# A change to a kernel

A Trainium2 kernel in raw Bass. Each change is traced through the code before it is run; then its result is given, and at the end why.

## The inputs

From the reference program:

~~~python
kernel_name = 'mk_vit_tower_d2_tok_img768_r4_90d567'
~~~

The reference program's inputs, by name, type and shape:

~~~text
x: float32 [64, 3, 224, 224]
L0_tok_W: float32 [192, 768]
L0_tok_b: float32 [192]
L0_tok_class_token: float32 [1, 192]
L0_tok_pos_embed: float32 [197, 192]
L0_attn_proj_w: float32 [192, 192]
L0_attn_proj_b: float32 [192]
L0_ffn_w_fc: float32 [768, 192]
L0_ffn_b_fc: float32 [768]
L0_ffn_w_proj: float32 [192, 768]
L0_ffn_b_proj: float32 [192]
L0_ffn_alpha_e: float32 [3]
L0_ffn_alpha_r: float32 [3]
L1_attn_W_qkv: float32 [192, 2304]
L1_attn_W_0: float32 [768, 192]
L1_ffn_w1: float32 [768, 192]
L1_ffn_b1: float32 [768]
L1_ffn_alpha_w1: float32 [768]
L1_ffn_alpha_a1: float32 [192]
L1_ffn_w2: float32 [192, 768]
L1_ffn_b2: float32 [192]
L1_ffn_alpha_w2: float32 [192]
L1_ffn_alpha_a2: float32 [768]
~~~

## The kernel

This version passes the check below. Parts that the changes do not touch are left out, as marked.

~~~python
from contextlib import ExitStack
import concourse.bass as bass
from concourse import mybir
F32 = mybir.dt.float32
F16 = mybir.dt.float16
BF16 = mybir.dt.bfloat16
ALU = mybir.AluOpType
ACT = mybir.ActivationFunctionType
AX = mybir.AxisListType
P = 128
D = 192
KH = 96
LO = D - P
PATCH_K = 6
SEQ = 197
# ... lines 16 to 18 left out
HID = 768
HC = HID // P
# ... lines 21 to 31 left out
def build(nc, A, out):
    n_img = A["x"].shape[0]
    with ExitStack() as ctx:
        def sb(name, shape, dt=F32):
            return ctx.enter_context(nc.sbuf_tensor(name, shape, dt))
        S = {
# ... lines 38 to 47 left out
            "fc_bias": sb("fc_bias", [P, HC]),
            "fp": sb("fp", [P, 2, HC, D], F16),
            "fp_bias": sb("fp_bias", [P, D]),
            "wqkv": sb("wqkv", [P, 2, 2, 3 * HID], F16),
            "wo": sb("wo", [P, 2, HC, D], F16),
            "q1": sb("q1", [KH, 2, HID], BF16),
            "q2": sb("q2", [P, HC, D], BF16),
            "q1_scale": sb("q1_scale", [P, HC]),
            "q1_bias": sb("q1_bias", [P, HC]),
# ... lines 57 to 71 left out
def normalise_twice(nc, S, dst, j, rows, i, c):
    h, scalars = S["h"], [S[k][0:rows, bass.ds(j, 1)] for k in ("mean", "rstd")]
    nc.vector.tensor_scalar(dst[:, 0:P], h[0:rows, i, c, 0:P], *scalars, ALU.subtract, ALU.mult)
    twice = h[0:rows, i, c, P:D].unsqueeze(1).to_broadcast([rows, 2, LO])
    return nc.vector.tensor_scalar(dst[:, P:2 * P].rearrange("p (a b) -> p a b", a=2), twice, *scalars, ALU.subtract, ALU.mult)
def stage_tools(nc, ctx):
    def sb(name, shape, dt=F32):
        return ctx.enter_context(nc.sbuf_tensor(name, shape, dt))
# ... lines 80 to 84 left out
def embed_patches(nc, A, S, n_img):
    h, BUF, RAW_FROM, RAW_SIZE = S["h"], 4, 16, 48 * 2 * D
    with ExitStack() as ctx:
        sb, ps, sem = stage_tools(nc, ctx)
# ... lines 89 to 109 left out
        r_w2 = raw(P, HC, D)
        a_w1 = raw(KH, HID)
        a_w1c = raw(P, HC)
        a_w2 = raw(P, D)
        r_wo = raw(P, HC, D)
# ... lines 115 to 133 left out
        bank_b = ps("w_bias", [P, HC])
# ... lines 135 to 161 left out
        with nc.Block() as block:
# ... lines 163 to 182 left out
            def _(pool):
# ... lines 184 to 186 left out
                def low_parts(g, b):
                    pool.wait_ge(patch_hi[b], g + 1)
                    p = parts[b]
                    nc.gpsimd.tensor_tensor(p[:, 1, :, 0:SEQ], patches[b][:], p[:, 0, :, 0:SEQ], ALU.subtract).then_inc(patch_split[b], 1)
                rounds(pool, low_parts)
            @block.scalar
            def _(act):
                def copy(dst, src):
                    return nc.scalar.activation(dst, src, ACT.Copy)
# ... lines 196 to 214 left out
            def _(pe):
# ... lines 216 to 224 left out
                def turn_weights():
# ... lines 226 to 232 left out
                    for f in range(HC):
# ... lines 234 to 238 left out
            def _(dve):
# ... lines 240 to 277 left out
                def take_turned_weights():
                    dve.wait_ge(weights_hi, 1)
                    v.tensor_tensor(S["fc"][:, 1], r_fc[:], S["fc"][:, 0], ALU.subtract)
                    dve.wait_ge(turned, 1)
                    for n in range(3):
                        hi, lo = (S["fp"][:, part, 2 * n:2 * n + 2, :] for part in range(2))
                        then(v.tensor_copy(hi, bank_t[n][:]))
                        then(v.tensor_tensor(lo, bank_t[n][:], hi, ALU.subtract))
# ... lines 286 to 302 left out
                def quantised_weights():
                    for k in range(2):
                        then(v.tensor_tensor(r_w1[:, k], r_w1[:, k], a_w1[:], ALU.mult))
                    for k in range(HC):
# ... lines 307 to 310 left out
                def low_weights():
                    dve.wait_ge(weights_hi, 2)
                    v.tensor_tensor(S["wo"][:, 1], r_wo[:], S["wo"][:, 0], ALU.subtract)
                    v.tensor_tensor(S["pw"][:, 1], r_pw[:], S["pw"][:, 0], ALU.subtract)
                    then(v.tensor_tensor(S["wqkv"][:, 1], r_qkv[:], S["wqkv"][:, 0], ALU.subtract))
# ... lines 316 to 320 left out
                v.tensor_tensor(tok_w[:, 1], r_tok[:], tok_w[:, 0], ALU.subtract).then_inc(tok_split, 1)
# ... lines 322 to 326 left out
def norm_tables(nc, sb, sem, S, tag):
# ... lines 328 to 334 left out
    def vector(dve):
# ... lines 336 to 343 left out
        then(v.tensor_tensor(tmp[0][:], st[:, :, 1], st[:, :, 4], ALU.subtract))
# ... lines 345 to 359 left out
def pipeline(eng, turns, order):
    pairs = 2 * turns
# ... lines 362 to 366 left out
    end = turns - (1 + deepest) // 2
# ... lines 368 to 376 left out
def attention_0(nc, S, n_img):
    h, mean, rstd = S["h"], S["mean"], S["rstd"]
    turns = n_img // 4
    SP = SEQ + 1
    SCALE = float(16) ** -0.5
    with ExitStack() as ctx:
        sb, ps, sem = stage_tools(nc, ctx)
# ... lines 384 to 410 left out
        with nc.Block() as block:
            @block.vector
            def _(dve):
                v = nc.vector
                norm_v(dve)
                def normalise(u, b):
                    dve.wait_ge(keys_added[b], u)
                    for m in range(2):
                        i = image(u, b, m)
                        for c in range(2):
                            last = v.tensor_scalar(xn[b][0:ROWS[c], m, c, :], h[0:ROWS[c], i, c, :],
                                                   mean[0:ROWS[c], bass.ds(2 * i + c, 1)], rstd[0:ROWS[c], bass.ds(2 * i + c, 1)],
                                                   ALU.subtract, ALU.mult)
                    last.then_inc(xn_made[b], 1)
                def split_x(u, b):
                    dve.wait_ge(xn_hi[b], u + 1)
                    for c in range(2):
                        last = v.tensor_tensor(xs[b][0:ROWS[c], 1, :, c, :], xn[b][0:ROWS[c], :, c, :],
                                               xs[b][0:ROWS[c], 0, :, c, :], ALU.subtract)
# ... lines 430 to 435 left out
                def split_probabilities(u, b):
# ... lines 437 to 439 left out
                    v.tensor_tensor(prs[b][:, 1, :], pr[b][:], prs[b][:, 0, :], ALU.subtract).then_inc(pr_split[b], 1)
# ... lines 441 to 444 left out
                def split_o(u, b):
                    dve.wait_ge(o_hi[b], u + 1)
                    for m in range(2):
                        own, other = (slice(k * NQ, (k + 1) * NQ) for k in (m, 1 - m))
                        last = v.scalar_tensor_tensor(out=o[b][other, :, m], in0=bank_o[own, 0:D].rearrange("p (r j) -> p j r", j=3),
                                                      scalar=rinv[b][own, 0:1], in1=o[b][own, :, m], op0=ALU.mult, op1=ALU.subtract)
# ... lines 451 to 464 left out
                pipeline(dve, turns, [(finish, -1), (split_o, 0), (maximum, 1), (split_x, 2), (split_probabilities, 1),
                                      (statistics, -1), (take_turned_p, 1), (normalise, 3)])
            @block.gpsimd
            def _(pool):
# ... lines 469 to 481 left out
                pipeline(pool, turns, [(add_keys, 3)])
            @block.scalar
            def _(act):
                norm_s(act)
                def split_x(u, b):
                    act.wait_ge(xn_made[b], u + 1)
                    act.wait_ge(mixed[b], u)
                    for c in range(2):
                        last = nc.scalar.activation(xs[b][0:ROWS[c], 0, :, c, :], xn[b][0:ROWS[c], :, c, :], ACT.Copy)
                    last.then_inc(xn_hi[b], 1)
                def take_turned_x(u, b):
                    act.wait_ge(turned_x[b], u + 1)
                    for part in range(2):
                        last = nc.scalar.activation(xt[b][:, part, :, :, 0:SEQ], bank_x[part][:, :, :, 0:SEQ], ACT.Copy)
                    last.then_inc(xt_taken[b], 1)
                def exponentials(u, b):
                    act.wait_ge(max_made[b], u + 1)
                    nc.scalar.activation(pr[b][:], bank_s[:, 0:NK], ACT.Exp, bias=nmx[b][:, 0:1], scale=SCALE,
                                         accum_out=rsum[b][:, 0:1]).then_inc(exp_made[b], 1)
                    act.wait_ge(exp_made[b], u + 1)
                    nc.scalar.activation(prs[b][:, 0, :], pr[b][:], ACT.Copy).then_inc(pr_hi[b], 1)
                def scale_o(u, b):
                    act.wait_ge(mixed[b], u + 1)
                    act.wait_ge(sum_inverted[b], u + 1)
                    for m in range(2):
                        own = slice(m * NQ, (m + 1) * NQ)
                        last = nc.scalar.activation(o[b][own, :, m], bank_o[own, 0:D].rearrange("p (r j) -> p j r", j=3), ACT.Copy,
                                                    scale=rinv[b][own, 0:1])
                    last.then_inc(o_hi[b], 1)
                pipeline(act, turns, [(scale_o, 0), (split_x, 2), (exponentials, 1), (take_turned_x, 2)])
            @block.tensor
            def _(pe):
                t = nc.tensor
                def turn_x(u, b):
                    pe.wait_ge(xn_split[b], u + 1)
                    pe.wait_ge(xt_taken[1 - b], u + b)
                    for part in range(2):
                        for m in range(2):
                            for c in range(2):
                                for k in range(2):
                                    last = t.transpose(bank_x[part][:, k, m, COLS[c]], xs[b][0:ROWS[c], part, m, c, k * KH:(k + 1) * KH],
                                                       S["ident16"][0:ROWS[c], 0:ROWS[c]])
                    last.then_inc(turned_x[b], 1)
                def score(u, b):
                    pe.wait_ge(xt_taken[b], u + 1)
                    pe.wait_ge(exp_made[1 - b], u + b)
                    for k in range(2):
                        for n, (pa, pb) in enumerate(PARTS):
                            for m in range(2):
                                last = t.matmul(bank_s[m * NQ:(m + 1) * NQ, 0:NK], xt[b][:, pa, k, m, 0:NQ], xt[b][:, pb, k, m, NQ:SEQ],
                                                start=(k == 0 and n == 0), stop=(k == 1 and n == 2))
                    last.then_inc(scored[b], 1)
                def turn_p(u, b):
                    pe.wait_ge(pr_split[b], u + 1)
                    pe.wait_ge(pt_done[1 - b], u + b)
                    for part in range(2):
                        t.transpose(bank_p[0:TAIL, part, P:2 * P], prs[b][:, part, NK1:NK], S["ident16"][:])
                        last = t.transpose(bank_p[NK1:P, part, 0:P], prs[b][:, part, 0:NK1], S["ident16"][:])
                    last.then_inc(turned_p[b], 1)
                def mix(u, b):
                    pe.wait_ge(pt_done[b], u + 1)
                    pe.wait_ge(o_split[1 - b], u + b)
                    for m in range(2):
                        for n, (pa, pb) in enumerate(PARTS):
                            t.matmul(bank_o[m * NQ:(m + 1) * NQ, 0:D], pt[b][0:TAIL, pa, P + m * NQ:P + (m + 1) * NQ],
                                     xs[b][0:TAIL, pb, m, 1, :], start=(n == 0), stop=False)
                        for n, (pa, pb) in enumerate(PARTS):
                            last = t.matmul(bank_o[m * NQ:(m + 1) * NQ, 0:D], pt[b][NK1:P, pa, m * NQ:(m + 1) * NQ],
                                            xs[b][NK1:P, pb, m, 0, :], start=False, stop=(n == 2))
                    last.then_inc(mixed[b], 1)
                def project(u, b):
                    pe.wait_ge(scored[b], 1)
                    pe.wait_ge(o_split[b], u + 1)
                    pe.wait_ge(h_done[1 - b], u + b)
                    for j in range(3):
                        for part in range(2):
                            last = t.matmul(bank_r[:, 0:D], o[b][:, j].rearrange("p m r -> p (m r)"), S["pw"][:, part, j, :],
                                            start=(j == 0 and part == 0), stop=(j == 2 and part == 1))
                    last.then_inc(projected[b], 1)
                pipeline(pe, turns, [(mix, 0), (score, 1), (project, 0), (turn_p, 1), (turn_x, 2)])
def mlp_0(nc, S, n_img):
    h, mean, rstd = S["h"], S["mean"], S["rstd"]
    turns = n_img // 4
    PAIR = 2 * SEQ
    with ExitStack() as ctx:
# ... lines 567 to 573 stand in the diff
        bank_y = [ps(f"m_bank_y{m}", [P, 512]) for m in range(2)]
        two = lambda name: [sem(f"m_{name}{b}") for b in range(2)]
        xn_made, turned, xt_hi, xt_split, made_y, h_done, bias_added = (
            two("xn_made"), two("turned"), two("xt_hi"), two("xt_split"), two("made_y"), two("h_done"), two("bias_added"))
        fc_made, gelu_made, hid_hi, hid_split = sem("m_fc_made"), sem("m_gelu_made"), sem("m_hid_hi"), sem("m_hid_split")
        norm_v, norm_s = norm_tables(nc, sb, sem, S, "n1")
        def image(u, b, m):
            return 4 * u + 2 * b + m
        def chunks_before(u, b):
            return (2 * u + b) * HC
        with nc.Block() as block:
            @block.vector
            def _(dve):
                v = nc.vector
                norm_v(dve)
                def normalise(u, b):
                    for m in range(2):
                        i = image(u, b, m)
                        for c in range(2):
                            last = normalise_twice(nc, S, xn[b][0:ROWS[c], m, c], 2 * i + c, ROWS[c], i, c)
                    last.then_inc(xn_made[b], 1)
                def split_x(u, b):
                    dve.wait_ge(xt_hi[b], u + 1)
                    v.tensor_tensor(xt[b][:, 2, :], bank_x[0][:, 0:PAIR], xt[b][:, 0, :], ALU.subtract)
                    last = v.tensor_tensor(xt[b][LO:P, 1, :], bank_x[1][LO:P, 0:PAIR], xt[b][LO:P, 1, :], ALU.subtract)
                    last.then_inc(xt_split[b], 1)
# ... lines 600 to 609 stand in the diff
                    dve.wait_ge(bias_added[b], u + 1)
                    for m in range(2):
                        i = image(u, b, m)
                        for c in range(2):
                            last = v.tensor_tensor(h[0:ROWS[c], i, c, :], bank_y[m][0:ROWS[c], c * D:(c + 1) * D],
                                                   h[0:ROWS[c], i, c, :], ALU.add)
                    last.then_inc(h_done[b], 1)
                    dve.wait_ge(h_done[b], u + 1)
                    for m in range(2):
                        i = image(u, b, m)
                        for c in range(2):
                            v.bn_stats(S["stats"][0:ROWS[c], 2 * i + c, :], h[0:ROWS[c], i, c, :])
                pipeline(dve, turns, [(normalise, 2), (split_hidden, 1), (split_x, 2), (finish, 0)])
            @block.gpsimd
            def _(pool):
                def add_bias(u, b):
                    pool.wait_ge(xn_made[b], u + 1)
                    for m in range(2):
                        i = image(u, b, m)
                        for c in range(2):
                            last = nc.gpsimd.tensor_tensor(h[0:ROWS[c], i, c, :], h[0:ROWS[c], i, c, :],
                                                           S["fp_bias"][0:ROWS[c], :], ALU.add)
                    last.then_inc(bias_added[b], 1)
                pipeline(pool, turns, [(add_bias, 2)])
            @block.scalar
            def _(act):
                norm_s(act)
                def split_x(u, b):
                    act.wait_ge(turned[b], u + 1)
# ... lines 639 to 655 stand in the diff
                def turn_x(u, b):
                    pe.wait_ge(xn_made[b], u + 1)
                    pe.wait_ge(xt_split[1 - b], u + b)
                    for m in range(2):
                        for c in range(2):
                            lo, x = m * SEQ + c * P, xn[b][0:ROWS[c], m, c, :]
                            t.transpose(bank_x[0][:, lo:lo + ROWS[c]], x[:, 0:P], S["ident"][0:ROWS[c], 0:ROWS[c]])
                            last = t.transpose(bank_x[1][:, lo:lo + ROWS[c]], x[:, P:2 * P], S["ident"][0:ROWS[c], 0:ROWS[c]])
                    last.then_inc(turned[b], 1)
                def up(u, b):
                    pe.wait_ge(xt_split[b], u + 1)
                    for f in range(HC):
                        n = chunks_before(u, b) + f
                        if not (isinstance(n, int) and n < 4):
                            pe.wait_ge(gelu_made, n - 3)
                        for j, (w, x) in enumerate(stacked_products(S["fc"], xt[b])):
                            last = t.matmul(bank_h[(2 * b + f) % 4][:, 0:PAIR], w[:, f * P:(f + 1) * P], x,
                                            start=(j == 0), stop=(j == 4))
                        last.then_inc(fc_made, 1)
                def down(u, b):
                    pe.wait_ge(hid_split, chunks_before(u, b) + HC)
                    pe.wait_ge(h_done[1 - b], u + b)
                    for m in range(2):
                        for c in range(2):
                            lo = m * SEQ + c * P
                            for f in range(HC):
                                for j, (pa, pb) in enumerate(PARTS):
                                    last = t.matmul(bank_y[m][0:ROWS[c], c * D:(c + 1) * D], hid[b][:, pa, f, lo:lo + ROWS[c]],
                                                    S["fp"][:, pb, f, :], start=(f == 0 and j == 0), stop=(f == HC - 1 and j == 2))
                    last.then_inc(made_y[b], 1)
                pipeline(pe, turns, [(up, 1), (turn_x, 2), (down, 0)])
def attention_1(nc, S, n_img):
    h = S["h"]
    SCALE = float(DH) ** -0.5
    VH = 2 * D
    PE_ORDER = ("s0 t4^ v3 m3^ x'  s1 t5^ q0' m4^ q1'  s2 t0 q2' m5^ q3'  "
                "s3 t1 q4' m0 w^  s4 t2 q5' m1 v0'  s5 t3 v1' m2 v2'").split()
    ACT_ORDER = ("t4^ v3 e0 x'  o1^ t5^ q0' e1 q1'  t0 q2' e2 q3'  "
                 "o2^ t1 q4' e3  t2 q5' e4 v0'  o0 t3 v1' e5 v2'").split()
    DVE_ORDER = ("m0 t4^ n' r0 v3 x'  m1 o1^ t5^ r1 q0' q1'  m2 t0 r2 q2' q3'  "
                 "m3 o2^ t1 r3 q4' w^  m4 t2 r4 q5' v0'  m5 o0 t3 r5 v1' v2'").split()
    JOB_BANK = {"v3": 2, "x'": 3, "q0'": 2, "q1'": 3, "q2'": 2, "q3'": 3, "q4'": 2, "w^": 3, "q5'": 2, "v0'": 3, "v1'": 2, "v2'": 3}
    MODES = {"before": lambda s: s.endswith("'"), "first": lambda s: not s.endswith("^"), "body": lambda s: True,
             "last": lambda s: not s.endswith("'"), "after": lambda s: s.endswith("^")}
    SHIFT = {"'": 1, "^": -1}
    def jobs(mode, bank, rounds):
        return [(s, rounds + SHIFT.get(s[-1], 0)) for s in PE_ORDER if MODES[mode](s) and JOB_BANK.get(s) == bank]
    def job_before(s, mode):
        modes = list(MODES)
        earlier = {"before": [], "body": ["body"]}.get(mode, modes[:modes.index(mode)][-1:])
        line = [x for m in earlier for x in jobs(m, JOB_BANK[s], -1)] + jobs(mode, JOB_BANK[s], 0)
        me = line.index((s, SHIFT.get(s[-1], 0)))
        return (line[me - 1][0], line[me - 1][1] - line[me][1]) if me else None
    with ExitStack() as ctx:
        sb, ps, sem = stage_tools(nc, ctx)
        xn = sb("b_xn", [P, 2, 2 * P])
        xt = sb("b_xt", [P, 3, SEQ], F16)
        qk = sb("b_qk", [P, 2, 2, PAIRS, SEQ], F16)
        kst = sb("b_kst", [P, 2, PAIRS, SEQ], F16)
        qst = sb("b_qst", [P, 2, 2, PAIRS, SEQ], F16)
        val = [sb(f"b_val{r}", [P, 2, 2, HID], F16) for r in range(2)]
        pr = [sb(f"b_pr{r}", [P, 2, 2, SEQ]) for r in range(3)]
        pt = [sb(f"b_pt{r}", [P, 2, 2, 2 * SEQ], F16) for r in range(2)]
        ot = sb("b_ot", [P, 2, PAIRS, SEQ], F16)
        mx = [sb(f"b_mx{r}", [P, 2, 2]) for r in range(2)]
        nmx = [sb(f"b_nmx{r}", [P, 2, 2]) for r in range(2)]
        rsum = [sb(f"b_rsum{r}", [P, 2, 2]) for r in range(2)]
        rinv = [sb(f"b_rinv{r}", [P, 2, 2]) for r in range(2)]
        banks = ps("b_banks", [P, 4, 512])
        bank_t = ps("b_bank_t", [P, 2, 512])
        bank_o = ps("b_bank_o", [P, 2, 512])
        stacked = [sem(f"b_stacked{a}") for a in range(2)]
        STACK = 16 * 8
        ready = [sem(f"b_ready{e}") for e in range(2)]
        freed = [sem(f"b_freed{e}") for e in range(2)]
        (xn_made, xt_hi, xt_split, qk_hi, qk_split, v_hi, v_split, max_found, max_made, inverted, prob_made,
         t_ready, pt_hi, pt_split, o_ready, ot_hi, ot_split, filled, x_ready, q_ready, v_ready, w_ready, h_updated) = map(sem, (
             "b_xn_made", "b_xt_hi", "b_xt_split", "b_qk_hi", "b_qk_split", "b_v_hi", "b_v_split", "b_max_found",
             "b_max_made", "b_inverted", "b_prob_made", "b_t_ready", "b_pt_hi", "b_pt_split", "b_o_ready", "b_ot_hi",
             "b_ot_split", "b_filled", "b_x_ready", "b_q_ready", "b_v_ready", "b_w_ready", "b_h_updated"))
# ... lines 736 to 759 left out
        with nc.Block() as block:
            @block.tensor
            def _(pe):
                t = nc.tensor
                def step(s, kind, n, i, img, mode, odd):
# ... lines 765 to 775 left out
                    elif kind == "q":
# ... lines 777 to 782 left out
                    elif kind == "v":
# ... lines 784 to 787 left out
                    elif kind == "s":
# ... lines 789 to 796 left out
                    elif kind == "t":
# ... lines 798 to 805 left out
                    elif kind == "m":
# ... lines 807 to 822 left out
                    elif kind == "w":
# ... lines 824 to 832 left out
            def _(act):
                norm_s(act)
                def copy(dst, src):
                    return nc.scalar.activation(dst, src, ACT.Copy)
                def step(s, kind, n, i, img, mode, odd):
# ... lines 838 to 842 left out
                    elif kind == "q":
# ... lines 844 to 846 left out
                    elif kind == "v":
                        c, col = n % 2, (n // 2) * VH
                        copy(val[odd][0:ROWS[c], 0, c, col:col + VH], banks[0:ROWS[c], k, 0:VH]).then_inc(v_hi, 1)
                    elif kind == "e":
# ... lines 851 to 857 left out
                    elif kind == "t":
# ... lines 859 to 861 left out
                    elif kind == "o":
# ... lines 863 to 868 left out
            def _(dve):
# ... lines 870 to 876 left out
                def low(dst, src, high):
                    return v.tensor_tensor(dst, src, high, ALU.subtract)
                def step(s, kind, n, i, img, mode, odd):
# ... lines 880 to 887 left out
                    elif kind == "x":
# ... lines 889 to 891 left out
                    elif kind == "q":
                        dve.wait_ge(qk_hi, PAIRS * img + n + 1)
                        low(qk[:, 1, :, n], banks[:, k, 0:2 * SEQ].rearrange("p (g t) -> p g t", g=2), qk[:, 0, :, n]).then_inc(qk_split, 1)
                    elif kind == "v":
# ... lines 896 to 899 left out
                    elif kind == "m":
# ... lines 901 to 907 left out
                    elif kind == "r":
                        dve.wait_ge(freed[1], PAIRS * img + n + 1)
                        v.reciprocal(rinv[n % 2][:], rsum[n % 2][:]).then_inc(inverted, 1)
                    elif kind == "t":
# ... lines 912 to 915 left out
                    elif kind == "o":
# ... lines 917 to 919 left out
                    elif kind == "w":
# ... lines 921 to 953 left out
def mlp_1(nc, S, out, n_img):
    h, mean, rstd = S["h"], S["mean"], S["rstd"]
    turns = n_img // 4
    PAIR = 2 * SEQ
    SP = SEQ + 1
    with ExitStack() as ctx:
        sb, ps, sem = stage_tools(nc, ctx)
# ... lines 961 to 963 left out
        act_out = [sb(f"z_act{r}", [P, PAIR]) for r in range(4)]
        hid = [sb(f"z_hid{b}", [P, HC, PAIR], BF16) for b in range(2)]
        res = [sb(f"z_res{b}", [P, 2, 2, D]) for b in range(2)]
        bank_x = ps("z_bank_x", [KH, 2, 2, 256], BF16)
        bank_h = [ps(f"z_bank_h{r}", [P, 512]) for r in range(4)]
# ... lines 969 to 973 left out
        fc_made, gelu_made, over_a2, rounded, hid_done = map(sem, ("z_fc_made", "z_gelu_made", "z_over_a2", "z_rounded", "z_hid_done"))
# ... lines 975 to 978 left out
        def chunks_before(u, b):
            return (2 * u + b) * HC
        LAG = 2
        with nc.Block() as block:
            @block.vector
            def _(dve):
# ... lines 985 to 988 left out
                def quantise(u, b):
                    dve.wait_ge(quantised[b], u)
                    for m in range(2):
                        i = image(u, b, m)
                        for c in range(2):
                            last = v.tensor_scalar(xn[b][0:ROWS[c], m, c, :], h[0:ROWS[c], i, c, :],
                                                   mean[0:ROWS[c], bass.ds(2 * i + c, 1)], rstd[0:ROWS[c], bass.ds(2 * i + c, 1)],
                                                   ALU.subtract, ALU.mult)
# ... lines 997 to 1006 left out
                def quantise_chunk(u, b, f):
                    n = chunks_before(u, b) + f
                    if f < HC:
                        a = act_out[f % 4][:]
                        dve.wait_ge(gelu_made, n + 1)
                        v.tensor_scalar(a, a, S["inv_a2"][:, 0:1], ROUND, ALU.mult, ALU.add).then_inc(over_a2, 1)
                    if f >= 1:
                        a = hid[b][:, f - 1, :]
# ... lines 1015 to 1023 left out
                pipeline(dve, turns, [(quantise_hidden(0, 1), 1), (finish, -1), (quantise_hidden(2), 1), (take_turned_x, 2),
                                      (quantise_hidden(3, 4, 5, 6), 1), (quantise, 3)])
            @block.gpsimd
            def _(pool):
# ... lines 1028 to 1044 left out
                pipeline(pool, turns, [(add_bias, 2), (add_stream, 0)])
            @block.sync
            def _(sp):
# ... lines 1048 to 1053 left out
                pipeline(sp, turns, [(store, 0)])
                for b in range(2):
                    sp.wait_ge(stored[b], 32 * turns)
            @block.scalar
            def _(act):
                norm_s(act)
                def gelu(u, b):
                    for f in range(HC + LAG):
                        n = chunks_before(u, b) + f
                        if f < HC:
                            act.wait_ge(fc_made, n + 1)
                            act.wait_ge(rounded, n - 3 if f >= 4 else chunks_before(u, b))
                            nc.scalar.activation(act_out[f % 4][:], bank_h[(2 * b + f) % 4][:, 0:PAIR], ACT.Gelu,
                                                 bias=S["q1_bias"][:, f:f + 1], scale=S["q1_scale"][:, f:f + 1]).then_inc(gelu_made, 1)
                        if f >= LAG:
                            act.wait_ge(over_a2, n - LAG + 1)
                            nc.scalar.activation(hid[b][:, f - LAG, :], act_out[(f - LAG) % 4][:], ACT.Copy, bias=-ROUND).then_inc(rounded, 1)
                pipeline(act, turns, [(gelu, 1)])
            @block.tensor
            def _(pe):
# ... lines 1074 to 1083 left out
                def up(u, b):
                    pe.wait_ge(xt_done[b], u + 1)
                    for f in range(HC):
                        n = chunks_before(u, b) + f
                        if not (isinstance(n, int) and n < 4):
                            pe.wait_ge(gelu_made, n - 3)
                        for k in range(2):
                            last = t.matmul(bank_h[(2 * b + f) % 4][:, 0:PAIR], S["q1"][:, k, f * P:(f + 1) * P],
                                            xt[b][:, k].rearrange("p m t -> p (m t)"), start=(k == 0), stop=(k == 1))
                        last.then_inc(fc_made, 1)
                def down(u, b):
                    pe.wait_ge(hid_done, chunks_before(u, b) + HC)
                    pe.wait_ge(scaled[1 - b], u + b)
                    for m in range(2):
                        for c in range(2):
                            lo = m * SEQ + c * P
                            for f in range(HC):
                                last = t.matmul(bank_y[0:ROWS[c], m, c * D:(c + 1) * D], hid[b][:, f, lo:lo + ROWS[c]],
                                                S["q2"][:, f, :], start=(f == 0), stop=(f == HC - 1))
                    last.then_inc(made_y[b], 1)
                pipeline(pe, turns, [(up, 1), (turn_x, 2), (down, 0)])
def laid_out(inp):
# ... lines 1106 to 1114 left out
    def chunks(a):
        return a.reshape(HC, P, -1).transpose(1, 0, 2)
# ... lines 1117 to 1122 left out
    return {
# ... lines 1124 to 1141 left out
        "alpha_w1_cols": f["L1_ffn_alpha_w1"].reshape(HC, P).T,
        "b1": f["L1_ffn_b1"].reshape(HC, P).T,
# ... lines 1144 to 1164 left out
~~~

## The check

Each version is built for the chip and then run in the instruction-level simulator with its race detector on. The run must end, and the outputs must be finite and agree with the reference within bounds. A version can fail by a data race, a semaphore race, a deadlock, NaN or inf, wrong values, a read of memory that it has not written, or a refusal by the build. The simulator fills memory that was never written with NaN and refuses most reads of bytes that still belong to an earlier tile.

## Change 1, to the kernel above

~~~diff
--- before.py
+++ after.py
@@ -567,7 +567,7 @@
         sb, ps, sem = stage_tools(nc, ctx)
         xn = [sb(f"m_xn{b}", [P, 2, 2, 2 * P]) for b in range(2)]
         xt = [sb(f"m_xt{b}", [P, 3, PAIR], F16) for b in range(2)]
-        act_out = [sb(f"m_act{r}", [P, PAIR]) for r in range(2)]
+        act_out = [sb(f"m_act{r}", [P, PAIR]) for r in range(4)]
         hid = [sb(f"m_hid{b}", [P, 2, HC, PAIR], F16) for b in range(2)]
         bank_x = [ps(f"m_bank_x{k}", [P, 512]) for k in range(2)]
         bank_h = [ps(f"m_bank_h{r}", [P, 512]) for r in range(4)]
@@ -600,10 +600,8 @@
                 def split_hidden(u, b):
                     for f in range(HC):
                         n = chunks_before(u, b) + f + 1
-                        dve.wait_ge(gelu_made, n)
-                        v.tensor_copy(hid[b][:, 0, f, :], act_out[f % 2][:]).then_inc(hid_hi, 1)
                         dve.wait_ge(hid_hi, n)
-                        v.tensor_tensor(hid[b][:, 1, f, :], act_out[f % 2][:], hid[b][:, 0, f, :], ALU.subtract)\
+                        v.tensor_tensor(hid[b][:, 1, f, :], act_out[(2 * b + f) % 4][:], hid[b][:, 0, f, :], ALU.subtract)\
                             .then_inc(hid_split, 1)
                 def finish(u, b):
                     dve.wait_ge(made_y[b], u + 1)
@@ -639,17 +637,23 @@
                     for k in range(2):
                         last = nc.scalar.activation(xt[b][:, k, :], bank_x[k][:, 0:PAIR], ACT.Copy)
                     last.then_inc(xt_hi[b], 1)
+                def high_hidden(u, b, f):
+                    act.wait_ge(gelu_made, chunks_before(u, b) + f + 1)
+                    nc.scalar.activation(hid[b][:, 0, f, :], act_out[(2 * b + f) % 4][:], ACT.Copy).then_inc(hid_hi, 1)
                 def gelu(u, b):
                     for f in range(HC):
                         n = chunks_before(u, b) + f
                         act.wait_ge(fc_made, n + 1)
-                        if f >= 2:
-                            act.wait_ge(hid_split, n - 1)
-                        else:
-                            act.wait_ge(hid_split, chunks_before(u, b))
-                        nc.scalar.activation(act_out[f % 2][:], bank_h[(2 * b + f) % 4][:, 0:PAIR], ACT.Gelu_apprx_tanh,
+                        if not (isinstance(n, int) and n < 4):
+                            act.wait_ge(hid_split, n - 3)
+                        nc.scalar.activation(act_out[(2 * b + f) % 4][:], bank_h[(2 * b + f) % 4][:, 0:PAIR], ACT.Gelu_apprx_tanh,
                                              bias=S["fc_bias"][:, f:f + 1]).then_inc(gelu_made, 1)
+                        if f >= 1:
+                            high_hidden(u, b, f - 1)
+                        elif not (isinstance(n, int) and n == 0):
+                            high_hidden(u + b - 1, 1 - b, HC - 1)
                 pipeline(act, turns, [(gelu, 1), (split_x, 2)])
+                high_hidden(turns - 1, 1, HC - 1)
             @block.tensor
             def _(pe):
                 t = nc.tensor
~~~

### Trace

1. The diff, hunk by hunk.
 - Hunk 1: `act_out` in `mlp_0` grows from 2 to 4 SBUF tiles of `[P, PAIR]` fp32.
 - Hunk 2: vector `split_hidden` loses its wait on `gelu_made` and its `tensor_copy` into `hid[b][:, 0, f, :]`. It keeps the wait on `hid_hi` and reads `act_out[(2 * b + f) % 4]`.
 - Hunk 3: scalar gains `high_hidden`, which writes `hid[b][:, 0, f, :]` and increments `hid_hi`. `gelu` now waits `hid_split >= n - 3`, writes slot `(2 * b + f) % 4`, and issues the copy of the previous chunk after each Gelu. One `high_hidden(turns - 1, 1, HC - 1)` follows the pipeline.

2. Space. PAIR = 394, so one tile is 1576 bytes per partition and the growth is 3152 bytes. The total cannot be formed because lines are left out, and the growth is small.

3. Slot numbering. HC = 6 and n = 12u + 6b + f, so n mod 4 = (2b + f) mod 4. Unit (0,0) uses slots 0,1,2,3,0,1 and unit (0,1) uses 2,3,0,1,2,3. Unit (1,0) starts at n = 12, slot 0. Writer, copy and subtract all use the same expression, so the ring is consistent across units.

4. Can Gelu n overwrite a slot still being read? The former occupant is chunk n-4. `hid_split >= n - 3` says the subtract of chunk n-4 has completed, and that subtract waited for `hid_hi` of n-3, so the copy had completed too. For n = 4 the wait is 1, which is chunk 0. For n = 0..3 the slots are fresh. Slot reuse is ordered.

5. Does removing the vector wait on `gelu_made` expose `act_out`? The scalar copy waits `gelu_made >= chunk + 1` before reading, then increments `hid_hi`; the vector waits `hid_hi >= n` with n = chunk + 1. The Gelu write reaches the vector read through both semaphores. The bank reuse in `up` still has its own wait, `gelu_made >= n - 3`.

6. Can the scalar write of `hid[b]` overtake the earlier `down` on that buffer? The scalar copy for unit p, f = 0 is issued after Gelu f = 1, hence after `fc_made >= 6p + 2`. Tensor issues `down` of p-2 before `up` of p by the list `[(up, 1), (turn_x, 2), (down, 0)]`. The Trainium skill's page on TensorE states that matmuls start and complete in program order, so that count implies the reads of unit p-2 are finished. This access is ordered.

7. Index of the deferred copy. `high_hidden(u + b - 1, 1 - b, HC - 1)` gives (u, 0) when b = 1 and (u-1, 1) when b = 0, the preceding unit in both cases. At n = 0 it is skipped, and the trailing call covers the last unit. Each chunk gets exactly one `hid_hi` increment, in order. The operands are SBUF to SBUF with an fp16 output on ScalarE, a copy form already used for `xt`.

8. Progress: when is chunk 5 of unit 0 copied? In `gelu(0,0)` the copies issued are those of chunks 0..4, at f = 1..5. After f = 5, `hid_hi` can reach only 5. The copy of chunk 5 sits in `gelu(0,1)` at f = 0, after `act.wait_ge(fc_made, n + 1)` with n = 6, so it needs `fc_made >= 7`.

9. What produces `fc_made` = 7? It is the f = 0 group of `up(0,1)` on tensor. Its first line is `pe.wait_ge(xt_split[b], u + 1)`, that is `xt_split[1] >= 1`.

10. What produces `xt_split[1]`? Vector `split_x(0,1)`. The vector list is `[(normalise, 2), (split_hidden, 1), (split_x, 2), (finish, 0)]`. Read as stage and lead in half-turns, the step that runs `split_hidden` of unit 0 runs `split_x` of unit 1 after it in the same list. The body of `pipeline` is partly left out, but leads are used this way in `mlp_0`: a producer carries a number at least as large as its consumer's, and each engine's list is its program order.

11. Does `split_hidden(0,0)` finish without chunk 5? Its last trip, f = 5, has n = 6 and executes `dve.wait_ge(hid_hi, 6)`. From step 8 the value is 5. The vector queue stops there with `split_x(0,1)` behind it.

12. Does another path break the circle? Scalar `split_x(0,1)` comes after `gelu(0,0)` and supplies `xt_hi[1]`, but the vector is not there to use it. Tensor `turn_x(0,1)` may be done, yet `up(0,1)` still needs the vector. `down(0,0)` comes after `up(0,1)` and itself needs `hid_split >= 6`. The trailing `high_hidden` lies after every Gelu. Nothing else increments `hid_hi`.

13. Was the circle there before? The old vector code made its high part itself after `gelu_made >= 6`, which Gelu chunk 5 gave without any need for unit 1. The new deferral ties the last chunk of each unit to the first chunk of the next.

14. Does it depend on the number of turns? With turns = 1 the units are (0,0) and (0,1), and the circle is already complete between these two. A later middle unit p would repeat it: `hid_hi >= 6p + 6` waits on scalar, scalar on `fc_made >= 6p + 7`, tensor on `xt_split` of unit p+1, and vector on its own `split_hidden(p)`.

15. Weighing. Slots, data ordering and buffer reuse close. The wait circle vector → scalar → tensor → vector is met in the first units on every schedule, with no timing dependence, before any output of this layer. The only unprinted support is the body of `pipeline`, whose printed use points one way. The forecast is a deadlock.

Verdict before the run: it deadlocks (chance of passing: 5 in 100).

### Result

The version deadlocked.

~~~text
DeadlockException: Deadlock detected!
simulate(): machine quiescent with 25 timeline(s) still parked — deadlock:
  core 0 I-2831: parked on SemWait { wait: SyncWait { sync_type: semaphore, id: 192, ant_name: Some("m_hid_hi"), wait_mode: sem_ge_imm, wait_value: Some(6), wait_reg: None }, receive_overhead_ns: 7 }
  core 0 I-3351: parked on SemWait { wait: SyncWait { sync_type: semaphore, id: 176, ant_name: Some("m_xn_made0"), wait_mode: sem_ge_imm, wait_value: Some(2), wait_reg: None }, receive_overhead_ns: 35 }
[cut]
~~~

## Trying a fix

Steps 8 to 12 found this: `m_hid_hi` with wait value 6 is the vector's last `split_hidden(0,0)` wait. `m_xn_made0` with wait value 2 awaits `normalise(1,0)`, queued behind it, and likely belongs to `add_bias(1,0)`. The copy of chunk 5 must precede the next unit's `fc_made` wait.

~~~diff
--- before.py
+++ after.py
@@ -651,8 +651,6 @@
                         if f >= 1:
                             high_hidden(u, b, f - 1)
-                        elif not (isinstance(n, int) and n == 0):
-                            high_hidden(u + b - 1, 1 - b, HC - 1)
+                    high_hidden(u, b, HC - 1)
                 pipeline(act, turns, [(gelu, 1), (split_x, 2)])
-                high_hidden(turns - 1, 1, HC - 1)
             @block.tensor
             def _(pe):
~~~

Each `gelu` unit now issues six copies, the last needing only its own `gelu_made` count, so `hid_hi` reaches 6 and the vector goes on to `split_x(0,1)`. Counts and copy order stay the same, and no space is added. The slot guard `hid_split >= n - 3` and the `down` before `up` order still cover the writes. A race that the deadlock hid remains a small risk, as does the left-out body of `pipeline`. Chance of passing: 93 in 100.

The patched version passed the check.

The run confirms that the wait circle is gone and that it hid no second fault that the check finds; the patched version was not run on a chip. The patch cures the fault. It gives up the deferral of chunk 5's copy across units: scalar now waits for that Gelu before it goes on to `split_x`. The try's owner for `m_xn_made0` rests on the left-out body of `pipeline`, and it says "likely". The patch is not the only mend that the printed code allows: the deferred copy could also stand at the head of the next unit's `gelu`, before `act.wait_ge(fc_made, n + 1)`, with the trailing call kept; that version was not run.

## Why change 1 failed

The rule comes from the code: a queue runs in order, so a wait may not depend on work that stands behind a wait of its own circle. Before the change vector made the high part itself, after a `gelu_made` count that the same unit supplied. A chip would hang too (not run); the Trainium skill's page on debugging hangs names unsatisfiable semaphore waits as a cause.

The trace in hindsight. The forecast was right, and by the true cause. Steps 8 to 12 decided it, and they hold; the passing run of the patched version, which moves only the last copy of each unit, bears them out. One side remark is false. Step 7 calls the new SBUF-to-SBUF copy a form already used for `xt`, but the `xt` copies in `mlp_0` read `bank_x`, which is PSUM. The verdict does not rest on it. Step 10 rested on the left-out body of `pipeline`, reading the numbers in its list as leads; the result agrees with that reading. Step 2 left the space total open because lines are left out; the version got as far as the simulator, so the build did not refuse it. Step 14's claim about later units was not tested, since the first one already stops.

To carry over. When a copy is moved to another engine and its last piece is deferred into the next round, count the consumer's final wait of the round and check whether the next round can start before that wait is met.
